# Setup of the gate bias rows in the pipelined conv / attention kernel: engine split between VectorE and GpSimd, with the start-up path it belongs to

A Trainium2 kernel in raw Bass, reviewed for correctness before it was run.

## The reference

~~~python
import numpy as np
import jax
import jax.numpy as jnp
def _softmax(x, axis=-1):
    return jax.nn.softmax(x, axis=axis)
def _gelu(x):
    return jax.nn.gelu(x, approximate=True)
def _silu(x):
    return jax.nn.silu(x)
def _sigmoid(x):
    return jax.nn.sigmoid(x)
def _layernorm(x, axis=-1, eps=1e-5):
    m = jnp.mean(x, axis=axis, keepdims=True)
    v = jnp.var(x, axis=axis, keepdims=True)
    return (x - m) / jnp.sqrt(v + eps)
def _scatter_add(tgt, idx, src, axis=0):
    return tgt.at[idx].add(src)
def _segment_sum(src, seg, n):
    return jax.ops.segment_sum(src, seg, n)
kernel_name = 'mk_conv_seq_d1_conv_nchw128_b465c2'
def setup_inputs(seed: int = 0):
    np.random.seed(seed)
    _w = jnp.asarray
    def _rec_inputs():
        import jax
        import jax.numpy as jnp
        _gk = jax.random.key(seed)
        x = -0.0005153 + 1.001 * jax.random.normal(jax.random.fold_in(_gk, 1), (32, 128, 28, 28), jnp.float32)
        return x
    x = _rec_inputs()
    def _L0_conv_setup():
        import jax, jax.numpy as jnp
        from jax import lax
        import numpy as np
        B, C, H, W, L = (32, 128, 28, 28, 8)
        HID = C
        R = C // 4
        def _lin(x, w, b):
            return x @ w.T + b
        def _cell(x, w1, b1, w2, b2):
            return _lin(jax.nn.relu(_lin(x, w1, b1)), w2, b2)
        def _dsu(inp, hx, cx, p):
            gates = _cell(inp, p['ih_w1'], p['ih_b1'], p['ih_w2'], p['ih_b2']) + _cell(hx, p['hh_w1'], p['hh_b1'], p['hh_w2'], p['hh_b2'])
            i_g, f_g, c_g = jnp.split(gates, 3, axis=-1)
            ncx = jax.nn.sigmoid(f_g) * cx + jax.nn.sigmoid(i_g) * jnp.tanh(c_g)
            nhx = jax.nn.sigmoid(ncx)
            return (nhx, ncx)
        def _attention(x, k, v):
            q = x.mean((-2, -1))
            if k is None:
                return (x, q[:, None, :], x[:, None])
            scores = jnp.einsum('bc,btc->bt', q, k) / jnp.sqrt(jnp.float32(q.shape[-1]))
            w = jax.nn.softmax(scores, axis=-1)
            ctx = jnp.einsum('bt,btchw->bchw', w, v)
            xo = x + ctx
            return (xo, jnp.concatenate([k, q[:, None, :]], axis=1), jnp.concatenate([v, xo[:, None]], axis=1))
        key = jax.random.key(seed)
        ks = jax.random.split(key, 8)
        rn = lambda k, sh, s: jax.random.normal(k, sh, dtype=jnp.float32) * s
        return {'x': jax.random.normal(ks[0], (B, C, H, W), dtype=jnp.float32), 'conv_w': rn(ks[1], (L, C, C, 3, 3), 0.02), 'conv_b': jnp.zeros((L, C), jnp.float32), 'ih_w1': rn(ks[2], (R, C), 0.05), 'ih_b1': jnp.zeros((R,), jnp.float32), 'ih_w2': rn(ks[3], (3 * HID, R), 0.05), 'ih_b2': jnp.zeros((3 * HID,), jnp.float32), 'hh_w1': rn(ks[4], (R, HID), 0.05), 'hh_b1': jnp.zeros((R,), jnp.float32), 'hh_w2': rn(ks[5], (3 * HID, R), 0.05), 'hh_b2': jnp.zeros((3 * HID,), jnp.float32)}
    _L0_conv_all = _L0_conv_setup()
    _L0_conv_in = {k: v for k, v in _L0_conv_all.items() if k in ('conv_w', 'conv_b', 'ih_w1', 'ih_b1', 'ih_w2', 'ih_b2', 'hh_w1', 'hh_b1', 'hh_w2', 'hh_b2', )}
    del _L0_conv_all
    return {
        "x": x,
        "L0_conv_conv_w": _L0_conv_in["conv_w"],
        "L0_conv_conv_b": _L0_conv_in["conv_b"],
        "L0_conv_ih_w1": _L0_conv_in["ih_w1"],
        "L0_conv_ih_b1": _L0_conv_in["ih_b1"],
        "L0_conv_ih_w2": _L0_conv_in["ih_w2"],
        "L0_conv_ih_b2": _L0_conv_in["ih_b2"],
        "L0_conv_hh_w1": _L0_conv_in["hh_w1"],
        "L0_conv_hh_b1": _L0_conv_in["hh_b1"],
        "L0_conv_hh_w2": _L0_conv_in["hh_w2"],
        "L0_conv_hh_b2": _L0_conv_in["hh_b2"],
    }
def reference(x, L0_conv_conv_w, L0_conv_conv_b, L0_conv_ih_w1, L0_conv_ih_b1, L0_conv_ih_w2, L0_conv_ih_b2, L0_conv_hh_w1, L0_conv_hh_b1, L0_conv_hh_w2, L0_conv_hh_b2):
    import jax
    import jax.numpy as jnp
    def _L0_conv_ref(x, conv_w, conv_b, ih_w1, ih_b1, ih_w2, ih_b2, hh_w1, hh_b1, hh_w2, hh_b2):
        import jax, jax.numpy as jnp
        from jax import lax
        import numpy as np
        B, C, H, W, L = (32, 128, 28, 28, 8)
        HID = C
        R = C // 4
        def _lin(x, w, b):
            return x @ w.T + b
        def _cell(x, w1, b1, w2, b2):
            return _lin(jax.nn.relu(_lin(x, w1, b1)), w2, b2)
        def _dsu(inp, hx, cx, p):
            gates = _cell(inp, p['ih_w1'], p['ih_b1'], p['ih_w2'], p['ih_b2']) + _cell(hx, p['hh_w1'], p['hh_b1'], p['hh_w2'], p['hh_b2'])
            i_g, f_g, c_g = jnp.split(gates, 3, axis=-1)
            ncx = jax.nn.sigmoid(f_g) * cx + jax.nn.sigmoid(i_g) * jnp.tanh(c_g)
            nhx = jax.nn.sigmoid(ncx)
            return (nhx, ncx)
        def _attention(x, k, v):
            q = x.mean((-2, -1))
            if k is None:
                return (x, q[:, None, :], x[:, None])
            scores = jnp.einsum('bc,btc->bt', q, k) / jnp.sqrt(jnp.float32(q.shape[-1]))
            w = jax.nn.softmax(scores, axis=-1)
            ctx = jnp.einsum('bt,btchw->bchw', w, v)
            xo = x + ctx
            return (xo, jnp.concatenate([k, q[:, None, :]], axis=1), jnp.concatenate([v, xo[:, None]], axis=1))
        p = dict(ih_w1=ih_w1, ih_b1=ih_b1, ih_w2=ih_w2, ih_b2=ih_b2, hh_w1=hh_w1, hh_b1=hh_b1, hh_w2=hh_w2, hh_b2=hh_b2)
        dn = ('NCHW', 'OIHW', 'NCHW')
        b = x.shape[0]
        k = v = None
        ht = jnp.zeros((1, b, HID), x.dtype)
        ct = jnp.zeros((1, b, HID), x.dtype)
        for idx in range(L):
            x = jax.nn.relu(lax.conv_general_dilated(x, conv_w[idx], (1, 1), 'SAME', dimension_numbers=dn) + conv_b[idx][None, :, None, None])
            seq = x.mean((-2, -1))
            nh, nc = _dsu(seq, ht[0], ct[0], p)
            ht, ct = (nh[None], nc[None])
            h_in, c_in = (ht[-1], ct[-1])
            if idx != 0:
                hx, cx = (h_in[0], c_in[0])
                kh, _ = _dsu(k, hx, cx, p)
                k = k * kh
                pooled = v.mean((-2, -1))
                vh, _ = _dsu(pooled, hx, cx, p)
                v = v * vh[..., None, None]
            x, k, v = _attention(x, k, v)
        return x
    def _gn(v, G=32, eps=1e-5):
        B_, C_, H_, W_ = v.shape
        g = v.reshape(B_, G, C_ // G, H_, W_)
        m = jnp.mean(g, axis=(2, 3, 4), keepdims=True)
        s = jnp.var(g, axis=(2, 3, 4), keepdims=True)
        return ((g - m) / jnp.sqrt(s + eps)).reshape(v.shape)
    def _ln_c(v, eps=1e-6):
        m = jnp.mean(v, axis=1, keepdims=True)
        s = jnp.var(v, axis=1, keepdims=True)
        return (v - m) / jnp.sqrt(s + eps)
    def _ln_t(v, eps=1e-5):
        m = jnp.mean(v, axis=-1, keepdims=True)
        s = jnp.var(v, axis=-1, keepdims=True)
        return (v - m) / jnp.sqrt(s + eps)
    def _to_tokens(v):
        B_, C_, H_, W_ = v.shape
        return v.reshape(B_, C_, H_ * W_).transpose(0, 2, 1)
    def _from_tokens(t, like):
        B_, C_, H_, W_ = like.shape
        return t.transpose(0, 2, 1).reshape(B_, C_, H_, W_)
    x = _L0_conv_ref(x, L0_conv_conv_w, L0_conv_conv_b, L0_conv_ih_w1, L0_conv_ih_b1, L0_conv_ih_w2, L0_conv_ih_b2, L0_conv_hh_w1, L0_conv_hh_b1, L0_conv_hh_w2, L0_conv_hh_b2)
    return x
_drawn_inputs = setup_inputs
def setup_inputs(seed=0):
    import zlib
    import numpy as np
    out = dict(_drawn_inputs(seed))
    spreads = {'L0_conv_conv_b': (0.0, 0.1),
     'L0_conv_ih_b1': (0.0, 0.8),
     'L0_conv_ih_b2': (0.0, 0.1),
     'L0_conv_hh_b1': (0.0, 0.8),
     'L0_conv_hh_b2': (0.0, 0.1)}
    factors = {'L0_conv_ih_w1': 8.0, 'L0_conv_ih_w2': 8.0, 'L0_conv_hh_w1': 3.311, 'L0_conv_hh_w2': 2.828}
    for name, (base, spread) in spreads.items():
        noise = np.random.default_rng([zlib.crc32(name.encode()), seed]).standard_normal(out[name].shape)
        drawn = base * np.exp(spread * noise) if base else spread * noise
        out[name] = jnp.asarray(drawn.astype(out[name].dtype))
    for name, factor in factors.items():
        out[name] = (out[name] * factor).astype(out[name].dtype)
    return out
~~~

## The kernel before

This version failed with a data race:

~~~text
RaceCondition: Serialization hazard (Pool instruction with Q7 core 4 writing SBUF partitions 64-79 then Pool instruction with Q7 core 0 writing SBUF partitions 64-79): the earlier instruction is Pool instruction #9 and engine Pool is only synchronized with Pool instructions through #5 when the current instruction issues; two Q7 cores both reading, or both writing, the same 16 SBUF partitions at the same time can corrupt data and hang the Pool engine (seen on trn2 hardware). Make the Pool engine wait for the earlier instruction's completion before it issues the current one.
Earlier instruction:
I-5902 :  PL Memset out=[dt.float32@old_cell_set:[[9, 128], [1, 1]]] mode=Const constant=0  update:S[consts_set]++1
Current instruction:
I-5903 :  PL Memset out=[dt.float32@hidden_set+9216:[[144, 2], [1, 144]]] mode=Const constant=1065353216  update:S[consts_set]++1
~~~

~~~python
import concourse.bass as bass
from concourse import mybir
from contextlib import ExitStack
B, C, H, W, L, R = 32, 128, 28, 28, 8, 32
PIX = H * W
HALF = W // 2
ROW = W + 2
STAGES = 4
ITERS = B + STAGES - 1
LOOP_FROM, LOOP_TO = STAGES + 1, B
TAPS = 9
GATES = 3
KW = 2 * R + 2
KEEP = [STAGES - t // 2 for t in range(L - 1)]
class Task:
    def __init__(self, i, half, stage):
        self.i, self.half, self.stage = i, half, stage
        self.layer = 2 * stage + half
        self.looped = not isinstance(i, int)
        self.gate_image = not self.looped and i == stage
def stages_of(i):
    if not isinstance(i, int):
        return list(range(STAGES))
    return [s for s in range(STAGES) if 0 <= i - s < B]
def tasks_of(i):
    return [Task(i, half, s) for half in range(2) for s in stages_of(i)]
def same_task(a, b):
    return a.half == b.half and a.stage == b.stage
def before(task, weight):
    if task.looped or task.i >= LOOP_FROM:
        total = sum(weight(t) for i in range(LOOP_FROM) for t in tasks_of(i))
        if task.looped:
            total = total + (task.i - LOOP_FROM) * sum(weight(t) for t in tasks_of(LOOP_FROM))
        else:
            total += sum(weight(t) for i in range(LOOP_FROM, task.i) for t in tasks_of(i))
    else:
        total = sum(weight(t) for i in range(task.i) for t in tasks_of(i))
    for t in tasks_of(task.i):
        if same_task(t, task):
            break
        total = total + weight(t)
    return total
def number(task):
    return before(task, lambda t: 1)
def attending(task):
    return before(task, lambda t: int(t.layer > 0))
def feeding(task):
    def made(t):
        return int(t.layer < L - 1) + int(starts_image(t))
    return 1 + before(task, made) + int(starts_image(task))
def starts_image(task):
    if task.half == 0 or (not task.looped and task.i + 1 >= B):
        return False
    return task.stage == 0
def following(task):
    mine = tasks_of(task.i)
    at = [same_task(t, task) for t in mine].index(True)
    if at + 1 < len(mine):
        return mine[at + 1]
    if not task.looped and task.i + 1 >= ITERS:
        return None
    return tasks_of(task.i + 1)[0]
def preceding(task):
    mine = tasks_of(task.i)
    at = [same_task(t, task) for t in mine].index(True)
    if at:
        return mine[at - 1]
    if not task.looped and task.i == 0:
        return None
    return tasks_of(task.i - 1)[-1]
def adjacent(a, b):
    return a is not None and b is not None and not a.looped and not b.looped and a.i - a.stage == b.i - b.stage
def own_passes(prev):
    if prev is None or not prev.gate_image:
        return []
    return [("seq", prev)] + ([("upd", prev)] if prev.layer else [])
def ahead_pass(cur, prev, nxt):
    if adjacent(prev, cur) and not cur.gate_image:
        return "upd", cur
    if cur is not None and nxt is not None and nxt.layer and not nxt.gate_image and not adjacent(cur, nxt):
        return "upd", nxt
    return None
def pass_table():
    table, count, per_loop, loop_base = {}, 0, 0, 0
    for i in range(ITERS):
        if i == LOOP_FROM:
            loop_base = count
        for t in tasks_of(i):
            ahead = ahead_pass(t, preceding(t), following(t))
            for kind, of in own_passes(preceding(t)) + ([ahead] if ahead else []):
                table[kind, of.i, of.half, of.stage] = count
                count += 1
        if i == LOOP_FROM:
            per_loop = count - loop_base
    return table, loop_base, per_loop
PASSES, LOOP_BASE, PER_LOOP = pass_table()
def pass_number(kind, task):
    if not task.looped:
        return PASSES[kind, task.i, task.half, task.stage]
    first = PASSES[kind, LOOP_FROM, task.half, task.stage]
    return first + (task.i - LOOP_FROM) * PER_LOOP
def dve_links(t):
    return 1 + t.layer if t.layer else 0
def conv_seq_kernel(nc, x, conv_w, conv_b, ih_w1, ih_b1, ih_w2, ih_b2, hh_w1, hh_b1, hh_w2, hh_b2, out):
    f32, f32r = mybir.dt.float32, mybir.dt.float32r
    ALU, ACT, AX = mybir.AluOpType, mybir.ActivationFunctionType, mybir.AxisListType
    with ExitStack() as ctx:
        def sb(name, shape, dt=f32):
            return ctx.enter_context(nc.sbuf_tensor(name, shape, dt))
        def ps(name):
            return ctx.enter_context(nc.psum_tensor(name, [128, 2, 512], f32))
        def sem(name):
            return ctx.enter_context(nc.semaphore(name))
        w_hi = [sb(f"w_hi{l}", [128, TAPS, 128], f32r) for l in range(L)]
        w_lo = [sb(f"w_lo{l}", [128, TAPS, 128], f32r) for l in range(L)]
        w_raw = sb("w_raw", [128, 2, C * TAPS])
        identity = sb("identity", [128, 128])
        conv_bias_raw = sb("conv_bias_raw", [L, 128])
        conv_bias = sb("conv_bias", [128, L])
        RING = 4
        op_hi = [sb(f"op_hi{b}", [128, H, ROW], f32r) for b in range(RING)]
        op_lo = [sb(f"op_lo{b}", [128, H, ROW], f32r) for b in range(RING)]
        hist = [sb(f"hist{t}", [128, KEEP[t], H, W]) for t in range(L - 1)]
        relu_out = sb("relu_out", [128, 2, H, W])
        x_in = sb("x_in", [128, PIX])
        x_out = sb("x_out", [128, PIX])
        state = sb("state", [128, STAGES, 3, L])
        pix_sum = sb("pix_sum", [128, 2, 1])
        query = sb("query", [128, 2, 1])
        products = sb("products", [128, 2, L])
        neg_max = sb("neg_max", [128, 2, 1])
        weights = sb("weights", [128, 2, L])
        weight_sum = sb("weight_sum", [128, 2, 1])
        inv_sum = sb("inv_sum", [128, 2, 1])
        factors = sb("factors", [128, 2, L])
        pooled_terms = sb("pooled_terms", [128, 2, L])
        pooled = sb("pooled", [128, 2, 1])
        score_ones = sb("score_ones", [128, 128])
        w1_raw = sb("w1_raw", [2 * R, 128])
        w2_raw = sb("w2_raw", [128, GATES, 2 * R])
        w1 = sb("w1", [128, 2 * R])
        w2 = sb("w2", [KW, GATES * 128])
        b1 = sb("b1", [2 * R, 1])
        hidden = sb("hidden", [KW, L + 1, 16])
        old_cell = sb("old_cell", [128, L + 1])
        gate_t = sb("gate_t", [128, GATES, 16])
        forget = sb("forget", [128, 16])
        take = sb("take", [128, 16])
        taken = sb("taken", [128, 16])
        cell = sb("cell", [128, 16])
        cell_t = sb("cell_t", [128, 16])
        factor = sb("factor", [128, 16])
        ones16 = sb("ones16", [128, 16])
        h_wide = sb("h_wide", [128, 16])
        SEQ = 15
        conv_ps = [ps("conv_ps0"), ps("conv_ps1")]
        prep_ps = ps("prep_ps")
        side_ps = ps("side_ps")
        score_ps = side_ps[:, 0, 0:L]
        hid_ps = side_ps[:, 1, 0:16]
        gate_ps = side_ps[:, 1, 64:64 + GATES * 16].rearrange("p (g n) -> p g n", g=GATES)
        consts_loaded = sem("consts_loaded")
        consts_set = sem("consts_set")
        ident_set = sem("ident_set")
        setup_transposed = sem("setup_transposed")
        setup_copied = sem("setup_copied")
        w_loaded = [sem("w_loaded0"), sem("w_loaded1")]
        w_transposed = sem("w_transposed")
        w_hi_done = sem("w_hi_done")
        w_lo_done = sem("w_lo_done")
        x_loaded = sem("x_loaded")
        hi_ready = sem("hi_ready")
        operand_ready = sem("operand_ready")
        conv_done = sem("conv_done")
        relu_done = sem("relu_done")
        query_ready = sem("query_ready")
        products_ready = sem("products_ready")
        scores_ready = sem("scores_ready")
        max_ready = sem("max_ready")
        exp_ready = sem("exp_ready")
        pooled_ready = sem("pooled_ready")
        attended = sem("attended")
        state_ready = sem("state_ready")
        link = sem("link")
        hid_mm = sem("hid_mm")
        hid_relu = sem("hid_relu")
        gates_mm = sem("gates_mm")
        gates_tanh = sem("gates_tanh")
        cell_ready = sem("cell_ready")
        cell_tanh = sem("cell_tanh")
        pass_done = sem("pass_done")
        pool_link = sem("pool_link")
        factor_ready = sem("factor_ready")
        h_ready = sem("h_ready")
        hh_mm = sem("hh_mm")
        hh_relu = sem("hh_relu")
        out_stored = sem("out_stored")
        block = ctx.enter_context(nc.Block())
        def lane(task):
            return (task.i - task.stage) % STAGES
        def slot_of(task, t):
            return (task.i - task.stage) % KEEP[t] if KEEP[t] > 1 else 0
        def two(task):
            return (task.stage if task.looped else number(task)) % 2
        def apart(eng, task):
            if task.looped:
                eng.wait_ge(consts_loaded, 16 * 9)
        def parities(ap):
            return ap.rearrange("p h (q j) -> p q h j", q=2)
        def walk(body, eng):
            for i in range(LOOP_FROM):
                body(i)
            with eng.Fori(LOOP_FROM, LOOP_TO) as i:
                body(i)
            for i in range(LOOP_TO, ITERS):
                body(i)
        def own_operand(t):
            ring = feeding(Task(LOOP_FROM, t.half, t.stage)) if t.looped else feeding(t)
            return feeding(t), ring % RING
        def image_operand(i):
            if isinstance(i, int):
                n = feeding(Task(i - 1, 1, 0)) - 1 if i else 0
                return n, n % RING
            return feeding(Task(i - 1, 1, 0)) - 1, (feeding(Task(LOOP_FROM, 1, 0)) - 1) % RING
        @block.sync
        def _(sp):
            sp.dma_start(x_in[:, :], x[0].rearrange("c h w -> c (h w)")).then_inc(x_loaded, 16)
            sp.dma_start(w_raw[:, 0, :], conv_w[0].rearrange("o i a b -> o (i a b)")).then_inc(w_loaded[0], 16)
            sp.dma_start(w_raw[:, 1, :], conv_w[1].rearrange("o i a b -> o (i a b)")).then_inc(w_loaded[1], 16)
            loads = 0
            for dst, src in (
                (w1_raw[0:R, :], ih_w1), (w1_raw[R:2 * R, :], hh_w1),
                (w2_raw[:, :, 0:R], ih_w2.rearrange("(g c) r -> c g r", g=GATES)),
                (w2_raw[:, :, R:2 * R], hh_w2.rearrange("(g c) r -> c g r", g=GATES)),
                (w2[2 * R:2 * R + 1, :], ih_b2.rearrange("(a n) -> a n", a=1)),
                (w2[2 * R + 1:2 * R + 2, :], hh_b2.rearrange("(a n) -> a n", a=1)),
                (b1[0:R, :], ih_b1.rearrange("(n a) -> n a", a=1)),
                (b1[R:2 * R, :], hh_b1.rearrange("(n a) -> n a", a=1)),
                (conv_bias_raw[:, :], conv_b),
            ):
                sp.dma_start(dst, src).then_inc(consts_loaded, 16)
                loads += 1
            assert loads == 9
            def iteration(i):
                if not isinstance(i, int) or i + 1 < B:
                    sp.wait_ge(operand_ready, image_operand(i)[0] + 1)
                    sp.dma_start(x_in[:, :], x[i + 1].rearrange("c h w -> c (h w)")).then_inc(x_loaded, 16)
                if isinstance(i, int) and i < STAGES - 1:
                    for l in (2 * i + 2, 2 * i + 3):
                        sp.wait_ge(w_transposed, 3 * (l - 1))
                        sp.dma_start(w_raw[:, l % 2, :], conv_w[l].rearrange("o i a b -> o (i a b)")).then_inc(
                            w_loaded[l % 2], 16)
                if not isinstance(i, int) or i >= STAGES - 1:
                    sp.wait_ge(attended, attending(Task(i, 1, STAGES - 1)) + 1)
                    sp.dma_start(out[i - (STAGES - 1)].rearrange("c h w -> c (h w)"), x_out[:, :]).then_inc(
                        out_stored, 16)
            for i in range(LOOP_FROM):
                iteration(i)
            with sp.Fori(LOOP_FROM, LOOP_TO - 1) as i:
                iteration(i)
            for i in range(LOOP_TO - 1, ITERS):
                iteration(i)
            sp.wait_ge(out_stored, 16 * B)
        @block.tensor
        def _(pe):
            pe.wait_ge(ident_set, 2)
            pe.wait_ge(consts_loaded, 16 * 9)
            nc.tensor.transpose(side_ps[:, 0, 2 * R:2 * R + L], conv_bias_raw[:, :], identity[0:L, 0:L])
            nc.tensor.transpose(side_ps[:, 0, 0:2 * R], w1_raw[:, :], identity[0:2 * R, 0:2 * R]).then_inc(
                setup_transposed, 1)
            for g in range(GATES):
                last = nc.tensor.transpose(side_ps[0:2 * R, 1, g * 128:(g + 1) * 128], w2_raw[:, g, :], identity[:, :])
            last.then_inc(setup_transposed, 1)
            def prepare(l):
                pe.wait_ge(w_loaded[l % 2], 16 * (l // 2 + 1))
                raw = w_raw[:, l % 2, :].rearrange("o (i k) -> o k i", k=TAPS)
                for r in range(3):
                    n = 3 * l + r
                    if n >= 2:
                        pe.wait_ge(w_lo_done, n - 1)
                    for k in range(3):
                        last = nc.tensor.transpose(prep_ps[:, n % 2, k * 128:(k + 1) * 128], raw[:, 3 * r + k, :],
                                                   identity[:, :])
                    last.then_inc(w_transposed, 1)
            def conv(t, first, end):
                l, acc = t.layer, conv_ps[two(t)]
                src = number(t) if not t.looped else number(Task(LOOP_FROM, t.half, t.stage))
                hi, lo = op_hi[src % RING], op_lo[src % RING]
                if first == 0:
                    pe.wait_ge(operand_ready, number(t) + 1)
                    if t.looped or number(t) >= 2:
                        pe.wait_ge(relu_done, number(t) - 1)
                at = 0
                for row in (1, 0, 2):
                    shift = row - 1
                    o0, o1 = max(0, -shift), H - max(0, shift)
                    for col in range(3):
                        starts = ((HALF + 1, 0), (1, HALF + 1), (HALF + 2, 1))[col]
                        tap = 3 * row + col
                        for w, operand in ((w_hi[l], hi), (w_hi[l], lo), (w_lo[l], hi)):
                            for q in range(2):
                                if first <= at < end:
                                    mm = nc.tensor.matmul(
                                        acc[:, q, o0 * HALF:o1 * HALF], w[:, tap, :],
                                        operand[:, o0 + shift:o1 + shift, starts[q]:starts[q] + HALF],
                                        start=at < 2, stop=at >= 6 * TAPS - 2, skip_group_check=True)
                                at += 1
                if end == 6 * TAPS:
                    mm.then_inc(conv_done, 1)
            def scores(t):
                n = attending(t)
                pe.wait_ge(products_ready, n + 1)
                if t.looped or n >= 1:
                    pe.wait_ge(exp_ready, n)
                nc.tensor.matmul(score_ps[:, 0:t.layer], score_ones[:, :], products[:, two(t), 0:t.layer],
                                 start=True, stop=True).then_inc(scores_ready, 1)
            def gate_first(kind, t):
                d, l = pass_number(kind, t), t.layer
                apart(pe, t)
                if kind == "seq":
                    pe.wait_ge(query_ready, number(t) + 1)
                    cols, rhs = slice(SEQ, SEQ + 1), query[:, two(t), :]
                else:
                    before_it = Task(t.i if t.half else t.i - 1, 1 - t.half, t.stage if t.half else t.stage - 1)
                    pe.wait_ge(state_ready, number(before_it) + 1)
                    cols, rhs = slice(0, 2 * l), state[:, lane(t), 0:2, 0:l]
                if t.looped or d >= 1:
                    pe.wait_ge(gates_tanh, d)
                nc.tensor.matmul(hid_ps[0:R, cols], w1[:, 0:R], rhs, start=True, stop=True).then_inc(hid_mm, 1)
            def gate_second(kind, t):
                d, l = pass_number(kind, t), t.layer
                m = l if kind == "seq" else l + 1
                cols = slice(SEQ, SEQ + 1) if kind == "seq" else slice(0, 2 * l)
                pe.wait_ge(hid_relu, d + 1)
                for g in range(GATES):
                    mm = nc.tensor.matmul(gate_ps[:, g, cols], w2[:, g * 128:(g + 1) * 128], hidden[:, m, cols],
                                          start=True, stop=True)
                mm.then_inc(gates_mm, 1)
            def hidden_state(m):
                pe.wait_ge(h_ready, m + 1)
                nc.tensor.matmul(hid_ps[0:2 * R, :], w1[:, :], h_wide[:, :], start=True, stop=True).then_inc(hh_mm, 1)
                pe.wait_ge(hh_relu, m + 1)
            def slot(cur, prev, nxt):
                alone = cur is None or adjacent(prev, cur)
                cut1, cut2 = (0, 0) if alone else (12, 30)
                if not alone:
                    conv(cur, 0, cut1)
                for kind, t in own_passes(prev):
                    gate_first(kind, t)
                    gate_second(kind, t)
                    if kind == "seq":
                        hidden_state(t.layer + 1)
                if prev is not None and prev.layer:
                    scores(prev)
                ahead = ahead_pass(cur, prev, nxt)
                if ahead:
                    gate_first(*ahead)
                if not alone:
                    conv(cur, cut1, cut2)
                if ahead:
                    gate_second(*ahead)
                if cur is not None:
                    conv(cur, cut2, 6 * TAPS)
            pe.wait_ge(setup_copied, 4)
            pe.wait_ge(consts_set, 6)
            hidden_state(0)
            def iteration(i):
                if isinstance(i, int) and i < STAGES:
                    for l in (2 * i, 2 * i + 1):
                        prepare(l)
                    pe.wait_ge(w_lo_done, 6 * (i + 1))
                for t in tasks_of(i):
                    slot(t, preceding(t), following(t))
            walk(iteration, pe)
            slot(None, tasks_of(ITERS - 1)[-1], None)
        @block.scalar
        def _(act):
            act.wait_ge(setup_transposed, 1)
            nc.scalar.activation(w1[:, :], side_ps[:, 0, 0:2 * R], ACT.Copy).then_inc(setup_copied, 1)
            nc.scalar.activation(conv_bias[:, :], side_ps[:, 0, 2 * R:2 * R + L], ACT.Copy).then_inc(setup_copied, 1)
            act.wait_ge(setup_transposed, 2)
            nc.scalar.activation(w2[0:2 * R, 0:256], side_ps[0:2 * R, 1, 0:256], ACT.Copy, scale=0.5).then_inc(
                setup_copied, 1)
            nc.scalar.activation(w2[0:2 * R, 256:384], side_ps[0:2 * R, 1, 256:384], ACT.Copy).then_inc(
                setup_copied, 1)
            def prepare(l):
                for r in range(3):
                    n = 3 * l + r
                    act.wait_ge(w_transposed, n + 1)
                    nc.scalar.activation(w_hi[l][:, 3 * r:3 * r + 3, :],
                                         prep_ps[:, n % 2, 0:384].rearrange("p (k o) -> p k o", k=3),
                                         ACT.Copy).then_inc(w_hi_done, 1)
            def hidden_state(m):
                act.wait_ge(hh_mm, m + 1)
                nc.scalar.activation(hidden[R:2 * R, m, :], hid_ps[R:2 * R, :], ACT.Relu,
                                     bias=b1[R:2 * R, :]).then_inc(hh_relu, 1)
            def gate_pass(kind, t):
                d, l = pass_number(kind, t), t.layer
                m = l if kind == "seq" else l + 1
                cols = slice(SEQ, SEQ + 1) if kind == "seq" else slice(0, 2 * l)
                act.wait_ge(hid_mm, d + 1)
                nc.scalar.activation(hidden[0:R, m, cols], hid_ps[0:R, cols], ACT.Relu,
                                     bias=b1[0:R, :]).then_inc(hid_relu, 1)
                act.wait_ge(gates_mm, d + 1)
                if t.looped or d >= 1:
                    act.wait_ge(pass_done, d)
                nc.scalar.activation(gate_t[:, :, cols], gate_ps[:, :, cols], ACT.Tanh).then_inc(gates_tanh, 1)
                act.wait_ge(cell_ready, d + 1)
                nc.scalar.activation(cell_t[:, cols], cell[:, cols], ACT.Tanh, scale=0.25).then_inc(cell_tanh, 1)
            def exponentials(t):
                act.wait_ge(max_ready, attending(t) + 1)
                nc.scalar.activation(weights[:, two(t), 0:t.layer], score_ps[:, 0:t.layer], ACT.Exp,
                                     bias=neg_max[:, two(t), :],
                                     accum_out=weight_sum[:, two(t), :]).then_inc(exp_ready, 1)
            def split_image(i):
                n, ring = image_operand(i)
                if not isinstance(n, int) or n >= RING:
                    act.wait_ge(conv_done, n - RING + 1)
                act.wait_ge(x_loaded, 16 * i + 16)
                for q in range(2):
                    ins = nc.scalar.activation(op_hi[ring][:, :, 1 + q * HALF:1 + (q + 1) * HALF],
                                               x_in[:, 1 - q:PIX:2].rearrange("p (h j) -> p h j", h=H), ACT.Copy)
                ins.then_inc(hi_ready, 1)
            def split(t):
                n, ring = own_operand(t)
                apart(act, t)
                if t.layer:
                    act.wait_ge(attended, attending(t) + 1)
                if t.looped or n >= RING:
                    act.wait_ge(conv_done, n - RING + 1)
                nc.scalar.activation(op_hi[ring][:, :, 1:W + 1], hist[t.layer][:, slot_of(t, t.layer)],
                                     ACT.Copy).then_inc(hi_ready, 1)
            def relu(t):
                n = number(t)
                if t.layer == 0:
                    apart(act, t)
                act.wait_ge(conv_done, n + 1)
                if t.looped or n >= 2:
                    act.wait_ge(query_ready, n - 1)
                    act.wait_ge(attended, attending(preceding(t)))
                if t.layer == 0 and (t.looped or t.i >= KEEP[0]):
                    act.wait_ge(attended, attending(t))
                dst = hist[0][:, slot_of(t, 0)] if t.layer == 0 else relu_out[:, two(t)]
                nc.scalar.activation(parities(dst),
                                     conv_ps[two(t)][:, :, 0:H * HALF].rearrange("p q (h j) -> p q h j", h=H),
                                     ACT.Relu, bias=conv_bias[:, t.layer:t.layer + 1],
                                     accum_out=pix_sum[:, two(t), :]).then_inc(relu_done, 1)
            def slot(cur, prev, nxt):
                for kind, t in own_passes(prev):
                    gate_pass(kind, t)
                    if kind == "seq":
                        hidden_state(t.layer + 1)
                if prev is not None and prev.layer:
                    exponentials(prev)
                ahead = ahead_pass(cur, prev, nxt)
                if ahead:
                    gate_pass(*ahead)
                if prev is not None:
                    if starts_image(prev):
                        split_image(prev.i + 1)
                    if prev.layer < L - 1:
                        split(prev)
                if cur is not None:
                    relu(cur)
            act.wait_ge(consts_loaded, 16 * 9)
            act.wait_ge(consts_set, 6)
            hidden_state(0)
            def iteration(i):
                if isinstance(i, int) and i < STAGES:
                    for l in (2 * i, 2 * i + 1):
                        prepare(l)
                if isinstance(i, int) and i == 0:
                    split_image(0)
                for t in tasks_of(i):
                    slot(t, preceding(t), following(t))
            walk(iteration, act)
            slot(None, tasks_of(ITERS - 1)[-1], None)
        @block.vector
        def _(dve):
            nc.vector.memset(score_ones[:, :], float(C) ** -0.5).then_inc(consts_set, 1)
            for b in range(RING):
                for op in (op_hi[b], op_lo[b]):
                    last = nc.vector.memset(op[:, :, 0:ROW:ROW - 1].bitcast(f32), 0.0)
            last.then_inc(consts_set, 1)
            def prepare(l):
                for r in range(3):
                    n = 3 * l + r
                    dve.wait_ge(w_hi_done, n + 1)
                    dst = w_lo[l][:, 3 * r:3 * r + 3, :]
                    nc.vector.tensor_tensor(dst, prep_ps[:, n % 2, 0:384].rearrange("p (k o) -> p k o", k=3),
                                            w_hi[l][:, 3 * r:3 * r + 3, :].bitcast(f32), ALU.subtract).then_inc(
                        w_lo_done, 1)
            def rest_image(i):
                n, ring = image_operand(i)
                dve.wait_ge(hi_ready, n + 1)
                for q in range(2):
                    cols = slice(1 + q * HALF, 1 + (q + 1) * HALF)
                    ins = nc.vector.tensor_tensor(op_lo[ring][:, :, cols],
                                                  x_in[:, 1 - q:PIX:2].rearrange("p (h j) -> p h j", h=H),
                                                  op_hi[ring][:, :, cols].bitcast(f32), ALU.subtract)
                ins.then_inc(operand_ready, 1)
            def rest(t):
                if starts_image(t):
                    rest_image(t.i + 1)
                if t.layer == L - 1:
                    return
                n, ring = own_operand(t)
                dve.wait_ge(hi_ready, n + 1)
                nc.vector.tensor_tensor(op_lo[ring][:, :, 1:W + 1], hist[t.layer][:, slot_of(t, t.layer)],
                                        op_hi[ring][:, :, 1:W + 1].bitcast(f32), ALU.subtract).then_inc(
                    operand_ready, 1)
            def deferred(t):
                return t is not None and (t.looped or STAGES - 1 <= t.i < B) and t.layer < L - 1
            def post(t, prev):
                n, l, b = number(t), t.layer, two(t)
                links = before(t, dve_links)
                dve.wait_ge(relu_done, n + 1)
                if t.looped or n >= 2:
                    dve.wait_ge(state_ready, n - 1)
                nc.vector.tensor_scalar(query[:, b, :], pix_sum[:, b, :], 1.0 / PIX, None, ALU.mult).then_inc(
                    query_ready, 1)
                if l:
                    a = attending(t)
                    dve.wait_ge(query_ready, n + 1)
                    dve.wait_ge(pass_done, pass_number("upd", t) + 1)
                    nc.vector.tensor_scalar(products[:, b, 0:l], state[:, lane(t), 0, 0:l], query[:, b, :], None,
                                            ALU.mult).then_inc(products_ready, 1)
                if deferred(prev):
                    rest(prev)
                if l:
                    dve.wait_ge(scores_ready, a + 1)
                    nc.vector.tensor_reduce(neg_max[:, b, :], score_ps[:, 0:l], AX.X, ALU.max,
                                            negate=True).then_inc(max_ready, 1)
                    dve.wait_ge(exp_ready, a + 1)
                    nc.vector.reciprocal(inv_sum[:, b, :], weight_sum[:, b, :]).then_inc(link, 1)
                    dve.wait_ge(link, links + 1)
                    nc.vector.scalar_tensor_tensor(factors[:, b, 0:l], weights[:, b, 0:l], inv_sum[:, b, :],
                                                   state[:, lane(t), 2, 0:l], ALU.mult, ALU.mult).then_inc(link, 1)
                    nc.vector.scalar_tensor_tensor(pooled_terms[:, b, 0:l], weights[:, b, 0:l], inv_sum[:, b, :],
                                                   state[:, lane(t), 1, 0:l], ALU.mult, ALU.mult,
                                                   accum_out=pooled[:, b, :]).then_inc(pooled_ready, 1)
                    dve.wait_ge(link, links + 2)
                    rows = "p h w -> p (h w)"
                    acc = relu_out[:, b].rearrange(rows) if l == L - 1 else hist[l][:, slot_of(t, l)].rearrange(rows)
                    src = relu_out[:, b].rearrange(rows)
                    for u in range(l if l < L - 1 else l - 1):
                        ins = nc.vector.scalar_tensor_tensor(
                            acc, hist[u][:, slot_of(t, u)].rearrange(rows), factors[:, b, u:u + 1],
                            src if u == 0 else acc, ALU.mult, ALU.add)
                        if u < l - 1:
                            ins.then_inc(link, 1)
                            dve.wait_ge(link, links + 3 + u)
                        else:
                            ins.then_inc(attended, 1)
                    if l == L - 1:
                        if t.looped or t.i >= STAGES:
                            dve.wait_ge(out_stored, 16 * (t.i - STAGES + 1))
                        for q in range(2):
                            part = slice(q * HALF, (q + 1) * HALF)
                            ins = nc.vector.scalar_tensor_tensor(
                                x_out[:, 1 - q:PIX:2].rearrange("p (h j) -> p h j", h=H),
                                hist[l - 1][:, slot_of(t, l - 1), :, part], factors[:, b, l - 1:l],
                                relu_out[:, b, :, part], ALU.mult, ALU.add)
                        ins.then_inc(attended, 1)
                if not deferred(t):
                    rest(t)
            def iteration(i):
                if isinstance(i, int) and i < STAGES:
                    for l in (2 * i, 2 * i + 1):
                        prepare(l)
                if isinstance(i, int) and i == 0:
                    rest_image(0)
                for t in tasks_of(i):
                    post(t, preceding(t))
            walk(iteration, dve)
        @block.gpsimd
        def _(pool):
            nc.gpsimd.memset(identity[:, :], 0.0).then_inc(ident_set, 1)
            pool.wait_ge(ident_set, 1)
            nc.gpsimd.affine_select(out=identity[:, :], in_=identity[:, :], compare_op=ALU.not_equal, fill=1.0,
                                    base=0, pattern=[[-1, 128]], channel_multiplier=1).then_inc(ident_set, 1)
            nc.gpsimd.memset(ones16[:, :], 1.0).then_inc(consts_set, 1)
            nc.gpsimd.memset(old_cell[:, 0:1], 0.0).then_inc(consts_set, 1)
            nc.gpsimd.memset(hidden[2 * R:KW, :, :], 1.0).then_inc(consts_set, 1)
            nc.gpsimd.memset(h_wide[:, :], 0.0).then_inc(h_ready, 1)
            pool.wait_ge(consts_loaded, 16 * 9)
            nc.gpsimd.tensor_scalar(w2[2 * R:KW, 0:256], w2[2 * R:KW, 0:256], 0.5, None, ALU.mult).then_inc(
                consts_set, 1)
            def gate_pass(kind, t):
                d, l = pass_number(kind, t), t.layer
                m = l if kind == "seq" else l + 1
                cols = slice(SEQ, SEQ + 1) if kind == "seq" else slice(0, 2 * l)
                pool.wait_ge(gates_tanh, d + 1)
                nc.gpsimd.tensor_tensor(take[:, cols], gate_t[:, 0, cols], gate_t[:, 2, cols], ALU.mult).then_inc(
                    pool_link, 1)
                nc.gpsimd.tensor_scalar(forget[:, cols], gate_t[:, 1, cols], 1.0, old_cell[:, m:m + 1],
                                        ALU.add, ALU.mult)
                pool.wait_ge(pool_link, 2 * d + 1)
                nc.gpsimd.tensor_tensor(taken[:, cols], take[:, cols], gate_t[:, 2, cols], ALU.add).then_inc(
                    pool_link, 1)
                pool.wait_ge(pool_link, 2 * d + 2)
                nc.gpsimd.tensor_tensor(cell[:, cols], forget[:, cols], taken[:, cols], ALU.add).then_inc(
                    cell_ready, 1)
                apart(pool, t)
                pool.wait_ge(cell_tanh, d + 1)
                nc.gpsimd.tensor_scalar(factor[:, cols], cell_t[:, cols], 0.5, 0.5, ALU.mult, ALU.add).then_inc(
                    factor_ready, 1)
                apart(pool, t)
                pool.wait_ge(factor_ready, d + 1)
                if kind == "seq":
                    nc.gpsimd.tensor_scalar(h_wide[:, :], ones16[:, :], factor[:, cols], None,
                                            ALU.mult).then_inc(h_ready, 1)
                    nc.gpsimd.tensor_scalar(old_cell[:, m + 1:m + 2], cell[:, cols], 0.5, None,
                                            ALU.mult).then_inc(pass_done, 1)
                else:
                    mine = state[:, lane(t)]
                    nc.gpsimd.tensor_tensor(mine[:, 0:2, 0:l], mine[:, 0:2, 0:l],
                                            factor[:, cols].rearrange("p (a n) -> p a n", a=2), ALU.mult)
                    nc.gpsimd.tensor_tensor(mine[:, 2, 0:l], mine[:, 2, 0:l], factor[:, l:2 * l],
                                            ALU.mult).then_inc(pass_done, 1)
            def append(t):
                n, l, b = number(t), t.layer, two(t)
                mine = state[:, lane(t)]
                apart(pool, t)
                pool.wait_ge(query_ready, n + 1)
                nc.gpsimd.tensor_copy(mine[:, 0, l:l + 1], query[:, b, :])
                nc.gpsimd.tensor_copy(mine[:, 2, l:l + 1], ones16[:, 0:1])
                if l:
                    apart(pool, t)
                    pool.wait_ge(pooled_ready, attending(t) + 1)
                    nc.gpsimd.tensor_tensor(mine[:, 1, l:l + 1], pooled[:, b, :], query[:, b, :],
                                            ALU.add).then_inc(state_ready, 1)
                else:
                    nc.gpsimd.tensor_copy(mine[:, 1, l:l + 1], query[:, b, :]).then_inc(state_ready, 1)
            def slot(cur, prev, nxt):
                for kind, t in own_passes(prev):
                    gate_pass(kind, t)
                if prev is not None:
                    append(prev)
                ahead = ahead_pass(cur, prev, nxt)
                if ahead:
                    gate_pass(*ahead)
            def iteration(i):
                for t in tasks_of(i):
                    slot(t, preceding(t), following(t))
            walk(iteration, pool)
            slot(None, tasks_of(ITERS - 1)[-1], None)
INPUTS = ["x", "L0_conv_conv_w", "L0_conv_conv_b", "L0_conv_ih_w1", "L0_conv_ih_b1", "L0_conv_ih_w2",
          "L0_conv_ih_b2", "L0_conv_hh_w1", "L0_conv_hh_b1", "L0_conv_hh_w2", "L0_conv_hh_b2"]
def kernel(**inputs):
    import numpy as np
    import concourse.bacc as bacc
    from concourse import mybir as mb
    from concourse.bass_utils import run_bass_kernel_spmd as run
    nc = bacc.Bacc("TRN2", target_bir_lowering=False, num_devices=1)
    arrays, args = {}, []
    for name in INPUTS:
        a = np.ascontiguousarray(inputs[name])
        arrays["in_" + name] = a
        args.append(nc.dram_tensor("in_" + name, a.shape, mb.dt.from_np(a.dtype), kind="ExternalInput").ap())
    args.append(nc.dram_tensor("out_0", (B, C, H, W), mb.dt.float32, kind="ExternalOutput").ap())
    conv_seq_kernel(nc, *args)
    return run(nc, [arrays], core_ids=[0]).results[0]["out_0"]
~~~

## The change

The kernel runs eight conv layers with history attention over 32 images as a four-stage software pipeline, with hand-placed semaphores on five engines. The change moves the two setup instructions that start at partition 64 (the ones rows of `hidden` and the halving of the bias rows of `w2`) from GpSimd to VectorE. Every remaining GpSimd instruction then starts at partition 0, so each Q7 core touches only its own 16 partitions. The `consts_set` total stays at six, so the waits on TensorE and ScalarE do not change.

~~~diff
--- before.py
+++ after.py
@@ -481,8 +481,12 @@
             for b in range(RING):
                 for op in (op_hi[b], op_lo[b]):
                     last = nc.vector.memset(op[:, :, 0:ROW:ROW - 1].bitcast(f32), 0.0)
             last.then_inc(consts_set, 1)
+            nc.vector.memset(hidden[2 * R:KW, :, :], 1.0).then_inc(consts_set, 1)
+            dve.wait_ge(consts_loaded, 16 * 9)
+            nc.vector.tensor_scalar(w2[2 * R:KW, 0:256], w2[2 * R:KW, 0:256], 0.5, None, ALU.mult).then_inc(
+                consts_set, 1)
             def prepare(l):
                 for r in range(3):
                     n = 3 * l + r
                     dve.wait_ge(w_hi_done, n + 1)
@@ -580,13 +584,9 @@
             nc.gpsimd.affine_select(out=identity[:, :], in_=identity[:, :], compare_op=ALU.not_equal, fill=1.0,
                                     base=0, pattern=[[-1, 128]], channel_multiplier=1).then_inc(ident_set, 1)
             nc.gpsimd.memset(ones16[:, :], 1.0).then_inc(consts_set, 1)
             nc.gpsimd.memset(old_cell[:, 0:1], 0.0).then_inc(consts_set, 1)
-            nc.gpsimd.memset(hidden[2 * R:KW, :, :], 1.0).then_inc(consts_set, 1)
             nc.gpsimd.memset(h_wide[:, :], 0.0).then_inc(h_ready, 1)
-            pool.wait_ge(consts_loaded, 16 * 9)
-            nc.gpsimd.tensor_scalar(w2[2 * R:KW, 0:256], w2[2 * R:KW, 0:256], 0.5, None, ALU.mult).then_inc(
-                consts_set, 1)
             def gate_pass(kind, t):
                 d, l = pass_number(kind, t), t.layer
                 m = l if kind == "seq" else l + 1
                 cols = slice(SEQ, SEQ + 1) if kind == "seq" else slice(0, 2 * l)
~~~

## The check

The check is the build for the chip, then a run in the instruction-level simulator with its race detector on. The run must end, and the outputs must be finite and agree with the reference within bounds. The ways it can end:

A. it passes
B. a data race: two accesses to the same memory (SBUF, PSUM or DRAM) that nothing orders, a PSUM bank conflict among them
C. a semaphore race: a wait that different increments can meet, or an increment or clear that is not ordered with a wait and can change what the wait sees
D. deadlock or hang: instructions wait on each other for ever, whether the build finds the cycle, the simulator stops, or the run times out
E. NaN or inf turns up in an output or on the way
F. wrong values: finite, but they differ from the reference by more than the check allows
G. a read of memory that was never written or still holds another tile's data, or an access out of bounds
H. the build refuses the kernel: no space, an operand or instruction that the hardware rules do not allow, or a check of the builder such as low-precision accumulation
I. the chip stops the program with an error

## The review, before the run

**The moved instructions.** `consts_set` now gets four increments from VectorE (`score_ones`, the border memsets, `hidden`, `w2`) and two from GpSimd (`ones16`, `old_cell`). The total is 6, and the only waits are `wait_ge(consts_set, 6)`, so no subset can satisfy them. The in-place scale of `w2[2 * R:KW, 0:256]` follows `dve.wait_ge(consts_loaded, 16 * 9)`, which is all nine DMAs. ScalarE writes `w2[0:2 * R, ...]`, on disjoint partitions. TensorE reads `w2` and `hidden` only after `setup_copied` 4 and `consts_set` 6. Source and destination patterns are identical, so a two-port mode does no harm.

**GpSimd after the change.** Every instruction covers 128 partitions from 0, so the reported cross-core hazard is gone. `forget` is unsignalled, but `pool_link >= 2*d+2` waits on the later `taken`. `cell`, `factor` and `old_cell` are ordered across passes because ScalarE waits `pass_done >= d` before each gate tanh.

**PSUM.** The four tensors use exactly 8 banks. `score_ps` is in bank 0 of `side_ps`, and the gate tiles are in bank 1. Readers finish before TensorE rewrites (`exp_ready`, `gates_tanh`, `hh_relu`). `prep_ps` alternates on `w_lo_done >= n-1`.

**Buffers and layout.** The operand ring is guarded by `conv_done >= n-RING+1`. `hist` depth `KEEP` covers layer 7 as last reader. `x_in`, `x_out` and `w_raw` reuse is waited for. The column starts for odd/even pixels and zero borders are right, and the first conv row covers all 392 columns with `start`. The tanh form of the gates matches the reference.

**Progress at the iteration 0/1 boundary (least trust).** Each engine issues in order. VectorE finishes `post(Task(0,1,0))` before iteration 1's `prepare(2)`. That task is layer 1, so `post` waits on `pass_done, pass_number("upd", t) + 1`.

By `pass_table`, pass 0 is the seq pass of `Task(0,0,0)`. Passes 1 and 2 are seq and upd of `Task(0,1,0)`, listed under `preceding(Task(1,0,0))`. VectorE therefore needs `pass_done >= 3`, while iteration 0 yields 1.

TensorE and ScalarE run passes 1 and 2 in the first `slot` of iteration 1, after their own `prepare(2)` and `prepare(3)`. After iteration 0, `w_lo_done` is 6.
- TensorE, n=6, needs 5: passes.
- TensorE, n=7, needs 6: passes.
- TensorE, n=8, needs `w_lo_done >= 7`, which is VectorE's first piece of `prepare(2)`.

VectorE is still inside `post`. ScalarE has done pieces 6 and 7 and waits for `w_transposed >= 9`. GpSimd waits for `gates_tanh >= 2`. The cycle is TensorE on VectorE, VectorE on GpSimd, GpSimd on ScalarE, ScalarE on TensorE. The weight DMAs for layers 2 and 3 have been issued, so no load can release it. The wait on `scores_ready` later in the same `post` has the same shape, since `scores(prev)` also sits behind `prepare`.

**Progress at i=31.** `walk` loops to `LOOP_TO = B`, so i=31 runs the looped body. There `starts_image` returns True for half 1, stage 0, and ScalarE waits `x_loaded >= 16*32+16 = 528`. SP issues 32 loads, 512 in total. The looped body also omits the upd pass for `Task(32,0,1)`, which `pass_table` counts in i=31. This is a second stall, never reached.

**Before the stall.** Setup and iteration 0 show no unordered access and no unwritten read. The earlier report stopped in GpSimd's setup, so it says nothing about iteration 1.

Chances: A 2%, B 4%, C 1%, D 90%, E 0.5%, F 0.5%, G 1%, H 1%, I 0%.

Forecast: D

## The result

The version deadlocked.

~~~text
DeadlockException: Deadlock detected!
simulate(): machine quiescent with 40 timeline(s) still parked — deadlock:
  core 0 I-302: parked on DeviceAcquire { device: Engine { engine: PE, component: WAIT_STAGE }, role: OTHER, parts: DeviceParts { mask: 65535, mode: 0 } }
  core 0 I-302: parked on SemWait { wait: SyncWait { sync_type: semaphore, id: 109, ant_name: Some("w_lo_done"), wait_mode: sem_ge_imm, wait_value: Some(7), wait_reg: None }, receive_overhead_ns: 29 }
  core 0 I-303: parked on DeviceAcquire { device: Engine { engine: PE, component: WAIT_STAGE }, role: OTHER, parts: DeviceParts { mask: 65535, mode: 0 } }
  core 0 I-304: parked on DeviceAcquire { device: Engine { engine: PE, component: WAIT_STAGE }, role: OTHER, parts: DeviceParts { mask: 65535, mode: 0 } }
  core 0 I-306: parked on DeviceAcquire { device: Engine { engine: PE, component: WAIT_STAGE }, role: OTHER, parts: DeviceParts { mask: 65535, mode: 0 } }
  core 0 I-3600: parked on SemWait { wait: SyncWait { sync_type: semaphore, id: 107, ant_name: Some("w_transposed"), wait_mode: sem_ge_imm, wait_value: Some(9), wait_reg: None }, receive_overhead_ns: 8 }
  core 0 I-3602: parked on DeviceAcquire { device: Engine { engine: Activation, component: WAIT_STAGE }, role: OTHER, parts: DeviceParts { mask: 65535, mode: 0 } }
  core 0 I-3604: parked on DeviceAcquire { device: Engine { engine: Activation, component: WAIT_STAGE }, role: OTHER, parts: DeviceParts { mask: 65535, mode: 0 } }
  core 0 I-3606: parked on DeviceAcquire { device: Engine { engine: Activation, component: WAIT_STAGE }, role: OTHER, parts: DeviceParts { mask: 65535, mode: 0 } }
  core 0 I-3608: parked on DeviceAcquire { device: Engine { engine: Activation, component: WAIT_STAGE }, role: OTHER, parts: DeviceParts { mask: 65535, mode: 0 } }
  core 0 I-3610: parked on DeviceAcquire { device: Engine { engine: Activation, component: WAIT_STAGE }, role: OTHER, parts: DeviceParts { mask: 65535, mode: 0 } }
  core 0 I-4547: parked on SemWait { wait: SyncWait { sync_type: semaphore, id: 130, ant_name: Some("pass_done"), wait_mode: sem_ge_imm, wait_value: Some(3), wait_reg: None }, receive_overhead_ns: 7 }
  core 0 I-4549: parked on DeviceAcquire { device: Engine { engine: DVE, component: WAIT_STAGE }, role: OTHER, parts: DeviceParts { mask: 65535, mode: 0 } }
  core 0 I-4551: parked on DeviceAcquire { device: Engine { engine: DVE, component: WAIT_STAGE }, role: OTHER, parts: DeviceParts { mask: 65535, mode: 0 } }
[cut]
~~~

## The repair

A later version passed the same check. Against the failing version:

~~~diff
--- before.py
+++ after.py
@@ -7,7 +7,7 @@
 ROW = W + 2
 STAGES = 4
 ITERS = B + STAGES - 1
-LOOP_FROM, LOOP_TO = STAGES + 1, B
+LOOP_FROM, LOOP_TO = STAGES + 1, B - 1
 TAPS = 9
 GATES = 3
 KW = 2 * R + 2
@@ -68,6 +68,10 @@
     if not task.looped and task.i == 0:
         return None
     return tasks_of(task.i - 1)[-1]
+def prepared_in(task):
+    if task is None or task.looped or task.i >= STAGES - 1 or task.half == 0 or task.stage != stages_of(task.i)[0]:
+        return ()
+    return 2 * task.i + 2, 2 * task.i + 3
 def adjacent(a, b):
     return a is not None and b is not None and not a.looped and not b.looped and a.i - a.stage == b.i - b.stage
 def own_passes(prev):
@@ -256,9 +260,9 @@
                         out_stored, 16)
             for i in range(LOOP_FROM):
                 iteration(i)
-            with sp.Fori(LOOP_FROM, LOOP_TO - 1) as i:
+            with sp.Fori(LOOP_FROM, LOOP_TO) as i:
                 iteration(i)
-            for i in range(LOOP_TO - 1, ITERS):
+            for i in range(LOOP_TO, ITERS):
                 iteration(i)
             sp.wait_ge(out_stored, 16 * B)
         @block.tensor
@@ -341,7 +345,8 @@
                 nc.tensor.matmul(hid_ps[0:2 * R, :], w1[:, :], h_wide[:, :], start=True, stop=True).then_inc(hh_mm, 1)
                 pe.wait_ge(hh_relu, m + 1)
             def slot(cur, prev, nxt):
-                alone = cur is None or adjacent(prev, cur)
+                alone = cur is None or adjacent(prev, cur) or (not cur.looped and cur.i == 1 and cur.half == 0
+                                                               and cur.stage == 0)
                 cut1, cut2 = (0, 0) if alone else (12, 30)
                 if not alone:
                     conv(cur, 0, cut1)
@@ -364,12 +369,14 @@
             pe.wait_ge(setup_copied, 4)
             pe.wait_ge(consts_set, 6)
             hidden_state(0)
+            for l in (0, 1):
+                prepare(l)
             def iteration(i):
                 if isinstance(i, int) and i < STAGES:
-                    for l in (2 * i, 2 * i + 1):
-                        prepare(l)
                     pe.wait_ge(w_lo_done, 6 * (i + 1))
                 for t in tasks_of(i):
+                    for l in prepared_in(t):
+                        prepare(l)
                     slot(t, preceding(t), following(t))
             walk(iteration, pe)
             slot(None, tasks_of(ITERS - 1)[-1], None)
@@ -426,6 +433,8 @@
                 apart(act, t)
                 if t.layer:
                     act.wait_ge(attended, attending(t) + 1)
+                else:
+                    act.wait_ge(relu_done, number(t) + 1)
                 if t.looped or n >= RING:
                     act.wait_ge(conv_done, n - RING + 1)
                 nc.scalar.activation(op_hi[ring][:, :, 1:W + 1], hist[t.layer][:, slot_of(t, t.layer)],
@@ -465,13 +474,13 @@
             act.wait_ge(consts_loaded, 16 * 9)
             act.wait_ge(consts_set, 6)
             hidden_state(0)
+            for l in (0, 1):
+                prepare(l)
+            split_image(0)
             def iteration(i):
-                if isinstance(i, int) and i < STAGES:
-                    for l in (2 * i, 2 * i + 1):
+                for t in tasks_of(i):
+                    for l in prepared_in(t):
                         prepare(l)
-                if isinstance(i, int) and i == 0:
-                    split_image(0)
-                for t in tasks_of(i):
                     slot(t, preceding(t), following(t))
             walk(iteration, act)
             slot(None, tasks_of(ITERS - 1)[-1], None)
@@ -568,13 +577,13 @@
                         ins.then_inc(attended, 1)
                 if not deferred(t):
                     rest(t)
+            for l in (0, 1):
+                prepare(l)
+            rest_image(0)
             def iteration(i):
-                if isinstance(i, int) and i < STAGES:
-                    for l in (2 * i, 2 * i + 1):
+                for t in tasks_of(i):
+                    for l in prepared_in(following(t)):
                         prepare(l)
-                if isinstance(i, int) and i == 0:
-                    rest_image(0)
-                for t in tasks_of(i):
                     post(t, preceding(t))
             walk(iteration, dve)
         @block.gpsimd
~~~

## Which parts matter

Each of these was run through the same check:

- only the part of the repair at lines 259 to 344 (from `with sp.Fori(LOOP_FROM, LOOP_TO - 1) as i:`) of the failing version: was refused by the build ("IndexError: For AP AP { tensor: Py(0x7ff4fed2a0c0), offset: Int(0), ap: BoxedI64Pairs([[100352, 32], [784, 128], [28, 28], [1, 28]]), const_val: None, runtime_checks: RuntimeChecks(None), dep_tracking_offset: None }, index RuntimeValue(val=BinaryOp(left=RuntimeValue(val=RegisterHandles(handles=(RegisterHandle(name="SP_SP___fori_90_i_snap_93", engine=SP),)), min_val=5, max_val=31, guaranteed_mod_val=0, out_of_modulus=1), right=RuntimeValue(val=1, min_val=1, max_val=1, guaranteed_mod_val=0, out_of_modulus=1), op=add), min_val=6, max_val=32, guaranteed_mod_")
- the repair without its part at lines 10 to 10 (from `LOOP_FROM, LOOP_TO = STAGES + 1, B`) of the failing version: was refused by the build ("IndexError: For AP AP { tensor: Py(0x7f0baefc6020), offset: Int(0), ap: BoxedI64Pairs([[100352, 32], [784, 128], [28, 28], [1, 28]]), const_val: None, runtime_checks: RuntimeChecks(None), dep_tracking_offset: None }, index RuntimeValue(val=BinaryOp(left=RuntimeValue(val=RegisterHandles(handles=(RegisterHandle(name="SP_SP___fori_90_i_snap_93", engine=SP),)), min_val=5, max_val=31, guaranteed_mod_val=0, out_of_modulus=1), right=RuntimeValue(val=1, min_val=1, max_val=1, guaranteed_mod_val=0, out_of_modulus=1), op=add), min_val=6, max_val=32, guaranteed_mod_")
- the repair without its part at lines 429 to 429 (from `if t.looped or n >= RING:`) of the failing version: failed with a data race ("RaceCondition: Single-core race (core 0) / READ(hist0) without proper synchronization with prior op WRITE(hist0) which is Activation instruction #77, but this READ is only synchronized with Activation instructions through #74. / Prior Instruction I-4253 : ACT Activation wait:S[attended]>=3 out=[dt.float32@hist0_set+1568:[[3136, 128], [14, 2], [28, 28], [1, 14]], dt.float32@pix_sum_set:[[2, 128], [1, 1]]] in=[dt.float32@conv_ps0_set:[[1024, 128], [512, 2], [1, 392]], dt.float32@conv_bias_set:[[8, 128], [1, 1]], 1, 0] func=ActivationFunctionType.Relu  upda")
- only the part of the repair at lines 10 to 10 (from `LOOP_FROM, LOOP_TO = STAGES + 1, B`) of the failing version: deadlocked, as before
- only the part of the repair at lines 71 to 71 (from `def adjacent(a, b):`) of the failing version: deadlocked, as before
- only the part of the repair at lines 429 to 429 (from `if t.looped or n >= RING:`) of the failing version: deadlocked, as before

## Why

**The fault.** VectorE and TensorE place the weight preparation of layers 2 and 3 on the wrong side of work the other needs. For i below `STAGES`, `iteration(i)` calls `prepare(l)` for `l in (2 * i, 2 * i + 1)` at its head on TensorE, ScalarE and VectorE. In these iterations the last task belongs to image 0, and its gate passes run in the first `slot` of the next iteration.

Code order on each engine:
- VectorE: `post(Task(0,1,0))` closes iteration 0, and `prepare(2)` opens iteration 1. Inside `post` stands `dve.wait_ge(pass_done, pass_number("upd", t) + 1)`. `pass_table` gives 0 to the seq pass of `Task(0,0,0)`, and 1 and 2 to seq and upd of `Task(0,1,0)`. The wait is therefore for 3.
- TensorE: passes 1 and 2 are in the slot of `Task(1,0,0)`, behind `prepare(2)` and `prepare(3)`. In `prepare(2)`, `pe.wait_ge(w_lo_done, n - 1)` asks for 5, 6 and 7. Layers 0 and 1 give 6, and the seventh is VectorE's first piece of `prepare(2)`.
- ScalarE: the same passes stand behind its `prepare(2)`. Piece n=8 needs `w_transposed` 9, and TensorE has made 8.
- GpSimd needs the `gates_tanh` of those passes before it can raise `pass_done`.

The tool prints these three waits: `w_lo_done` 7, `w_transposed` 9, `pass_done` 3. The engine change in setup has no part in this. The earlier version stopped at a race in GpSimd's setup, and the repair keeps the moved instructions.

**What removes it.** `prepared_in` moves layers 2 and 3 in front of the slot of `Task(0,1,0)` on TensorE and ScalarE, and through `following(t)` in front of `post(Task(0,0,0))` on VectorE. Layers 0 and 1 move ahead of the walk. All three engines then finish layers 2 and 3 before VectorE reaches the `pass_done` wait. This is a cure by reordering: no wait is dropped. The helper alone, at line 71, has no caller and deadlocked as before.

The `alone` exception for `Task(1,0,0)` removes a second cycle by the code. `conv(cur, 0, cut1)` stands before the gate passes and waits `operand_ready` 3. That third increment comes from `rest_image(1)` at the end of `post(Task(0,1,0))`, after the `pass_done` wait. This cycle was not run by itself.

**Other faults behind the stall.**
- The `relu_done` wait in `split` is needed: without it the run ended in a race on `hist0`. The relu in that message waits `attended` 3 and writes at offset 1568 = 2 × 784, which is `Task(2,0,0)`. For the next task no gate pass lies between that relu and `split`, so nothing waits for the write. The added line alone leaves the deadlock.
- `LOOP_TO = B - 1` keeps i=31 out of the looped body. There `starts_image` is true and ScalarE would wait `x_loaded` 528 against 512. Alone it deadlocked as before.
- Removing `LOOP_TO = B - 1` alone, or applying alone the part with the changed SP loop and `alone`, gives an index refusal, because SP then reads `x[i + 1]` up to 32. The changed SP loop therefore needs the new `LOOP_TO`. The reverse is not shown: with line 10 alone the kernel built and then deadlocked as before. Those runs do not show the i=31 stall.

**Not settled.** No run isolates the moved `prepare` calls or the `alone` line. That both are needed rests on the order of the code.

## On a chip

A chip would hang as well, since the cycle is made of semaphore waits in the engines' own instruction order and nothing outside can raise them. This rests on the code, and on the Trainium skill's page "Debugging Trainium Hangs", which names an unsatisfiable set of semaphore waits as a usual cause of kernel hangs.

## The review in hindsight

The forecast was right, and all three printed waits appear in it with their values. The deciding step was "TensorE, n=8, needs `w_lo_done >= 7`, which is VectorE's first piece of `prepare(2)`", set against the `pass_done >= 3` that `pass_table` gives for the task still in `post`.

Two places were left open. After the first cycle and the `scores_ready` wait of the same shape, the review went on to i=31 and called it "a second stall". A nearer one stands in the same slot. `conv(cur, 0, cut1)` for `Task(1,0,0)` waits `operand_ready` 3 before the gate passes, and `rest_image(1)` supplies it only at the end of the blocked `post`. The repair's `alone` line is aimed at it (not run by itself).

For `hist` the review checked only "covers layer 7 as last reader". It did not ask what orders ScalarE's `split` of layer 0 after ScalarE's own `relu`. `split` waits `attended` only `if t.layer:`. The run without the `relu_done` wait ends in a race there. Neither point changes the letter, as the stall comes first.

## What to carry to other kernels

When hand-synchronised engines run a software pipeline, write each engine's order across an iteration boundary side by side. Setup at the head of an iteration must not wait for an engine that still needs work queued behind that setup to finish the iteration before. A version that stopped early in setup says nothing about later trips: here a deadlock lay behind the first race, and another race behind the deadlock. A write and a read on one engine also need a wait or an explicit drain that orders them on every trip; waits on other engines may cover the pair on some trips and not on others, as with `hist0`.
